# A change to a kernel

A Trainium2 kernel in raw Bass. Each change is traced through the code before it is run; then its result is given, and at the end why.

## The inputs

The reference program's inputs, by name, type and shape:

~~~text
x: float32 [4, 512, 256]
ctx_1024: float32 [4, 1601, 256]
L0_attn_Wq: float32 [256, 1024]
L0_attn_Wk: float32 [256, 1024]
L0_attn_Wv: float32 [256, 1024]
L0_attn_Wo: float32 [1024, 256]
L0_attn_bo: float32 [256]
L0_attn_rel_pos_bias: float32 [16, 256]
L0_xattn_Wq: float32 [256, 256]
L0_xattn_bq: float32 [256]
L0_xattn_Wkv: float32 [512, 256]
L0_xattn_bkv: float32 [512]
L0_xattn_q_gamma: float32 [16]
L0_xattn_k_gamma: float32 [16]
L0_ffn_classifier_weight: float32 [40, 256]
L0_ffn_e_score_correction_bias: float32 [40]
L0_ffn_gate_up_proj: float32 [40, 256, 256]
L0_ffn_down_proj: float32 [32, 256, 128]
~~~

## The kernel

This version passes the check below. Parts that the changes do not touch are left out, as marked.

~~~python
import math
from collections import namedtuple
from contextlib import ExitStack
import concourse.bass as bass
from concourse import mybir
F32 = mybir.dt.float32
F32R = mybir.dt.float32r
I32 = mybir.dt.int32
ALU = mybir.AluOpType
ACT = mybir.ActivationFunctionType
AX = mybir.AxisListType
P = 128
B, T, D = 4, 512, 256
KD = D // P
TT = T // P
H = 16
DH = 64
PAIRS = H // 2
HD = H * DH
BIAS_LEN = 256
MASKED = -1.0e30
M_KEYS = 1601
XD = D // H
E_ROUTED, E_ALL, TOP_K, INTER = 32, 40, 6, 128
ROUTE_SCALE = 2.5
TILES = B * TT
LN_EPS = 1e-5
RMS_EPS = 1.1920928955078125e-07
RSQRT_MAGIC = 0x5F3759DF
REGION = B * T
# ... lines 31 to 37 stand in the diff
class Chain:
    def __init__(self, eng, sem):
        self.eng, self.sem, self.n = eng, sem, 0
    def then_wait(self, ins):
        self.n += 1
        ins.then_inc(self.sem, 1)
        self.eng.wait_ge(self.sem, self.n)
def rsqrt(dve, chain, out, x, tmp, done=None):
    chain.then_wait(dve.tensor_scalar(out.bitcast(I32), x.bitcast(I32), -0.5, float(RSQRT_MAGIC),
                                      ALU.mult, ALU.add))
    for step in range(3):
        chain.then_wait(dve.scalar_tensor_tensor(out=tmp, in0=out, scalar=-0.5, in1=out,
                                                 op0=ALU.mult, op1=ALU.mult))
        chain.then_wait(dve.tensor_tensor(tmp, tmp, x, ALU.mult))
        last = dve.scalar_tensor_tensor(out=out, in0=tmp, scalar=1.5, in1=out,
                                        op0=ALU.add, op1=ALU.mult)
# ... lines 54 to 57 left out
def layernorm(dve, chain, out, x, tiles, stats, mean_var, var, rstd, tmp, done=None):
    for t in range(tiles):
        last = dve.bn_stats(stats[:, t, :], x[:, t, :])
    chain.then_wait(last)
    for t in range(tiles):
        last = dve.bn_aggr(mean_var[:, t, :], stats[:, t, :])
# ... lines 64 to 67 left out
        last = dve.tensor_scalar(out[:, t, :], x[:, t, :], mean_var[:, t, 0:1], rstd[:, t:t + 1],
                                 ALU.subtract, ALU.mult)
# ... lines 70 to 72 left out
def self_attention(nc, held, x, wq, wk, wv, wo, bo, bias_rev, ext_scratch, x1, rows, parts):
    STEPS = PAIRS * TT
    LAG_T = 2
    LAG_PV = 4
# ... lines 77 to 79 left out
    BIAS_W = T + P
    NORM_X_AT = 12
    LOAD_X_AT = 15
    ADD_BO_AT = 20
    LOAD_XN_AT = 27
    LOADS_AT = STEPS * B - 5
    HALVES_AT = STEPS * B + 3
    NORM_AT = STEPS * B + 5
    FIRST = 26 - STEPS
    LAST = STEPS * B + LOAD_X_AT + 1
    CLEARED = E_ROUTED * B * T // P // (STEPS * B)
# ... lines 91 to 98 left out
    def fills_of(s):
        b, i = divmod(s, STEPS)
# ... lines 101 to 103 left out
    for s in range(FIRST, LAST):
# ... lines 105 to 110 left out
    with ExitStack() as ctx:
# ... lines 112 to 115 left out
        def sem(name):
            return held.enter_context(nc.semaphore("sa_" + name))
        ident = sb("ident", [P, P])
# ... lines 119 to 122 left out
        toeplitz = sb("toeplitz", [P, H, T])
        x_sb = sb("x", [P, TT, D])
        xn = sb("xn", [P, TT, D])
        xt_hi = sb("xt_hi", [P, KD, T], F32R)
        xt_lo = sb("xt_lo", [P, KD, T], F32R)
        v_sb = sb("v", [P, TT, HD])
        q_hi = [sb(f"q_hi{i}", [P, T], F32R) for i in range(2)]
        q_lo = [sb(f"q_lo{i}", [P, T], F32R) for i in range(2)]
        k_hi = [sb(f"k_hi{i}", [P, T], F32R) for i in range(2)]
        k_lo = [sb(f"k_lo{i}", [P, T], F32R) for i in range(2)]
        probs = sb("probs", [P, SLOTS, T])
        pt = sb("pt", [P, 4 * PT_W + TT * P])
        ot = sb("ot", [P, OUTS, T])
# ... lines 136 to 140 left out
        neg_max = sb("neg_max", [P, 2 * STEPS])
        sums = sb("sums", [P, 2 * STEPS])
        recip = sb("recip", [P, 2 * STEPS])
        blank = sb("blank", [P, ROW])
# ... lines 145 to 180 left out
        filled = sem("filled")
# ... lines 182 to 184 left out
        def wait_out(eng, f):
            if act_out[f]:
                eng.wait_ge(fill_out_act, act_out[f])
            if dve_out[f]:
                eng.wait_ge(fill_out, dve_out[f])
        def tile_of(t):
            pair, rest = divmod(t, 2 * TT)
            r, a = divmod(rest, 2)
# ... lines 193 to 195 left out
        def pt_blocks(h, r):
            at = pt_at(h, 0, r)
            return pt[:, at:at + (r + 1) * PT_K].rearrange("p (k c) -> p k c", c=PT_K)[:, :, 0:P]
# ... lines 199 to 201 left out
        def value_step(s):
            pair, at = divmod(s - LAG_PV - (TT - 1), TT)
            return (pair, at) if 0 <= pair < PAIRS * B and at in (0, 2) else None
        def run_sync(sp, first_loads):
            sp.dma_start(xn[:], x[0].rearrange("(t p) d -> p t d", p=P)).then_inc(xn_in, 16)
            sp.dma_start(ext[:, P:P + BIAS_LEN], bias_rev).then_inc(bias_in, 16)
            for n, (r, w) in enumerate(zip(raw, (wq, wk, wv))):
# ... lines 209 to 214 left out
            def load_toeplitz(p):
                sp.dma_start(toeplitz[:, 2 * p:2 * p + 2, :],
                             bass.AP(ext_scratch.tensor, 2 * p * BIAS_W + 1,
                                     [[1, P], [BIAS_W, 2], [1, T]])).then_inc(toep_in[p], 16)
            load_toeplitz(0)
            sp.dma_start(x_sb[:], x[0].rearrange("(t p) d -> p t d", p=P)).then_inc(x_in, 16)
            sp.dma_start(bo_row[:], bo.partition_broadcast(P)).then_inc(bo_in, 16)
            def clear_rows(first, blocks):
                sp.dma_start(rows[1 + first * P:1 + (first + blocks) * P, :]
                             .rearrange("(n p) w -> p n w", p=P),
                             blank[:].unsqueeze(1).to_broadcast([P, blocks, ROW])).then_inc(filled, 16)
            for s in range(FIRST, LAST):
                b, i = divmod(s, STEPS)
                if 0 <= s < STEPS * B:
                    if s == 0:
# ... lines 230 to 238 stand in the diff
                        load_toeplitz(p)
                    sp.dma_start(wo_sb[:], wo.rearrange("(c p) n -> p c n", p=P)).then_inc(wo_in, 16)
                if s == LOADS_AT:
                    weights_used(sp)
                    first_loads(sp)
                if i == LOAD_XN_AT and b + 2 < B:
                    sp.wait_ge(fill_psum, fill_at["xt", b + 1, KD - 1] + 1)
                    sp.dma_start(xn[:], x[b + 2].rearrange("(t p) d -> p t d", p=P)).then_inc(xn_in, 16)
                if i == LOAD_X_AT and b >= 1:
                    sp.wait_ge(fill_out, dve_out[fill_at["y", b - 1, TT - 1]])
                    sp.dma_start(x1[b - 1].rearrange("(t p) d -> p t d", p=P), x_sb[:]
                                 ).then_inc(x1_out, 16)
                    if b < B:
# ... lines 252 to 258 stand in the diff
            pool.affine_select(out=ident[:], in_=ident[:], compare_op=ALU.not_equal, fill=1.0,
                               base=0, pattern=[[-1, P]], channel_multiplier=1
                               ).then_inc(ident_ready, 1)
            pool.memset(blank[:], 0.0).then_inc(blank_ready, 1)
            pool.wait_ge(bo_in, 16)
            for s in range(STEPS * B):
                b, i = divmod(s, STEPS)
                for t in (2 * s, 2 * s + 1):
                    h, r, w = tile_of(t)
                    col = t % (2 * STEPS)
                    pool.wait_ge(recip_ready, s + 1)
# ... lines 270 to 275 left out
        def run_tensor(pe):
            def product(out, parts, chunks):
                n = 0
                for c in range(chunks):
                    (a_hi, a_lo), (b_hi, b_lo) = parts(c)
# ... lines 281 to 284 left out
            def fill(this):
# ... lines 286 to 289 left out
                if kind == "xt":
                    pe.wait_ge(xn_ready, b + 1)
                    for t in range(TT):
                        last = pe.transpose(pf[f % 2][:, t * P:(t + 1) * P],
                                            xn[:, t, i * P:(i + 1) * P], ident[:])
                elif kind in ("q", "k"):
                    which = "qk".index(kind)
# ... lines 297 to 302 left out
                elif kind == "v":
                    half, t = divmod(i, TT)
# ... lines 305 to 317 left out
            def scores(s):
# ... lines 319 to 325 left out
                for n, (u, v) in enumerate(((q_hi, k_hi), (q_hi, k_lo), (q_lo, k_hi))):
# ... lines 327 to 332 left out
            def turn(t):
# ... lines 334 to 337 left out
                for k in range(r + 1):
                    last = pe.transpose(ptr[t % 2][:, k * P:(k + 1) * P],
                                        probs[:, t % SLOTS, k * P:(k + 1) * P], ident[:])
                last.then_inc(pt_psum, 1)
            def times_v(pair, first):
                b, p = divmod(pair, PAIRS)
# ... lines 344 to 349 left out
                for k in (first, first + 1):
                    for a in range(2):
                        h = 2 * p + a
                        last = pe.matmul(po[a * DH:(a + 1) * DH, k * P:T],
# ... lines 354 to 359 left out
            for s in range(FIRST, LAST):
                if 0 <= s < STEPS * B:
# ... lines 362 to 364 left out
                if 0 <= s - LAG_T < STEPS * B:
# ... lines 366 to 369 left out
        def run_scalar(act):
            def high(this):
# ... lines 372 to 379 left out
                elif kind == "v":
                    half, t = divmod(i, TT)
# ... lines 382 to 388 left out
            def exps(t):
                h, r, w = tile_of(t)
                i = t % (2 * STEPS)
# ... lines 392 to 395 left out
            for n, (r, hi) in enumerate(zip(raw, w_hi)):
# ... lines 397 to 402 left out
            for s in range(FIRST + 1, LAST):
                if 0 <= s < STEPS * B:
# ... lines 405 to 408 left out
                if 0 <= s - LAG_T < STEPS * B:
# ... lines 410 to 415 left out
        def run_vector(dve, first_halves, first_norm):
# ... lines 417 to 437 left out
            def biased(t):
                h, r, w = tile_of(t)
                i = t % (2 * STEPS)
                if t < 2 * STEPS and t % (2 * TT) == 0:
# ... lines 442 to 483 left out
            for n, (r, hi, lo) in enumerate(zip(raw, w_hi, w_lo)):
# ... lines 485 to 491 left out
            for s in range(FIRST + 1, LAST):
                b, i = divmod(s, STEPS)
                if 0 <= s < STEPS * B:
                    biased(2 * s)
                    biased(2 * s + 1)
                if 0 <= s - LAG_T < STEPS * B:
# ... lines 498 to 503 left out
                if 0 <= s < STEPS * B:
# ... lines 505 to 513 left out
                    dve.wait_ge(o_psum, pair + 1)
                    dve.tensor_copy(ot[:, pair % OUTS, :], po[:]).then_inc(ot_ready, 1)
                if s == HALVES_AT:
                    first_halves(dve)
                if s == NORM_AT:
                    first_norm(dve)
                if 0 <= b < B - 1 and 0 <= i - NORM_X_AT < 2 * TT + 4:
                    norm_x(b + 1, i - NORM_X_AT)
        def weights_used(eng):
            eng.wait_ge(fill_psum, fill_at["k", B - 1, PAIRS - 1] + 1)
        def finished(eng):
# ... lines 525 to 531 stand in the diff
def cross_attention(nc, held, finished, psum_left, x1, ctx_t, wq_t, bq, wkv_t, bkv, q_gamma, k_gamma, x2, cls_t, score_bias, rows,
                    picked, sent):
    SAFE = 40.0
    ROWS = 2 * XD
    QUADS = H // 4
    KT = -(-M_KEYS // P)
    GROUPS = [(0, 4), (4, 8), (8, 12), (12, KT)]
    KB_OF = [0, 1, 0, 2]
    SLOTS = QUADS * KT
    LAG_PV = 2
    RING = 6
    TURNED = 3
    Q_RING = 6
    SPAN = 402
    SPAN_AT = [0, 400, 800, M_KEYS - SPAN]
# ... lines 547 to 565 left out
    LOAD_X_AT = 15
# ... lines 567 to 570 left out
    ROUTED = B - 1
# ... lines 572 to 589 left out
    def quad(j):
        b, r = divmod(j, SLOTS)
# ... lines 592 to 604 left out
    act_out, dve_out, prepared, before = {}, {}, {}, {}
# ... lines 606 to 625 left out
    def fill_of(batch, kind, i):
        return fill_at[batch - 1, PLAN.index((kind, i))]
    with ExitStack() as ctx:
        def sb(name, shape, dt=F32):
            return ctx.enter_context(nc.sbuf_tensor("xa_" + name, shape, dt))
        def sem(name):
            return held.enter_context(nc.semaphore("xa_" + name))
# ... lines 633 to 647 left out
        ident = sb("ident", [P, P])
# ... lines 649 to 654 left out
        xt = sb("xt", [P, KD, T])
        place_i = sb("place_i", [P, ROUTED * TT, TOP_K], I32)
# ... lines 657 to 666 left out
        q_aug = [sb(f"q_aug{i}", [P, Q_RING, T], F32R) for i in range(2)]
        v_one[1] = sb("v_one1", [P, KT, H, XD + 1])
        probs = sb("probs", [P, RING, 2, T])
        q_shift = sb("q_shift", [P, QUADS, T], F32R)
        o_sb = sb("o", [P, T])
# ... lines 672 to 679 left out
        packed_area = k_area[:].rearrange("p n d -> p (n d)")[:, 0:ROUTED * TT * ROW]
        packed = packed_area.rearrange("p (t w) -> p t w", w=ROW)
        meta = packed[:, :, D:].rearrange("p t (a k) -> p t a k", k=TOP_K)
# ... lines 683 to 685 left out
        def piece(area, at, n):
            return area.rearrange("p c n -> p (c n)")[:, at:at + n]
        def by_expert(area, at):
            return piece(area, at, TT * E_ALL).rearrange("p (t e) -> p t e", e=E_ALL)
        def with_sentinels(area, at):
            return piece(area, at, TT * (E_ALL + 2)).rearrange("p (t e) -> p t e", e=E_ALL + 2)
# ... lines 692 to 695 left out
        at = ROUTED * TT * ROW
        cls = piece(k_area[:], at, KD * E_ALL).rearrange("p (c e) -> p c e", c=KD)
        bias_row = piece(k_area[:], at + 80, E_ALL)
        region_at = piece(k_area[:], at + 120, E_ALL)
        trash_at = piece(k_area[:], at + 160, ROUTED * TT * TOP_K).rearrange("p (t k) -> p t k", k=TOP_K)
# ... lines 701 to 706 left out
        banks = ctx.enter_context(nc.psum_tensor("xa_banks", [P, 8, 512], F32))
# ... lines 708 to 749 left out
        xr_in = [sem(f"xr_in{r}") for r in range(ROUTED)]
# ... lines 751 to 762 left out
        def wait_out(eng, f):
            if act_out[f]:
                eng.wait_ge(prep_out_act, act_out[f])
            if dve_out[f]:
                eng.wait_ge(prep_out, dve_out[f])
# ... lines 768 to 828 left out
        def run_gpsimd(pool, more_consts):
            chain = Chain(pool, pool_chain)
            def cut(batch, g):
                i, n, count = (CUTS * batch + g) % 2, cut_size(g), CUTS * batch + g
                pool.wait_ge(ctx_in[i], 16 * (count // 2 + 1))
                before_b, before_g = divmod(count - 2, CUTS)
# ... lines 835 to 878 left out
            def numbered(dst, pattern, base, channel):
                n = math.prod(count for _, count in pattern)
                chain.then_wait(pool.iota(numbers[:, 0:n], pattern=pattern, base=base,
                                          channel_multiplier=channel))
                made = numbers[:, 0:n]
                if len(pattern) == 2:
                    made = made.rearrange("p (a b) -> p a b", b=pattern[1][1])
                chain.then_wait(pool.tensor_copy(dst, made))
            def route_consts():
                pool.wait_ge(prep_psum, fill_of(B - 1, "kt", KT - 1) + 1)
                chain.then_wait(pool.memset(ones_f, 1.0))
                chain.then_wait(pool.tensor_copy(ones_r, ones_f))
                chain.then_wait(pool.affine_select(out=earlier_f, in_=ones_f, compare_op=ALU.is_gt, fill=0.0,
                                                   base=0, pattern=[[1, P]], channel_multiplier=-1))
                chain.then_wait(pool.tensor_copy(earlier_r, earlier_f))
# ... lines 894 to 900 stand in the diff
                if n % (TT * TOP_K) == 0:
                    pool.wait_ge(row_ready, t // TT + 1)
                pool.indirect_dma_start(
                    out=rows, out_offset=bass.IndirectOffsetOnAxis(ap=place_i[:, t, k:k + 1], axis=0),
                    in_=packed[:, t, :], in_offset=None).then_inc(sent[0], 16)
            pool.wait_ge(wkv_in, 16)
            chain.then_wait(pool.memset(ident[:], 0.0))
            chain.then_wait(pool.memset(xt[:, 0, 0:P], 0.0))
            pool.affine_select(out=ident[:], in_=ident[:], compare_op=ALU.not_equal, fill=1.0,
                               base=0, pattern=[[-1, P]], channel_multiplier=1
                               ).then_inc(const_ready, 1)
# ... lines 912 to 920 left out
            for b in range(-1, B + 1):
                nb = b + 1
                for s in slots_of(b):
# ... lines 924 to 943 left out
                    if b == B - 1 and s >= SEND_FROM:
                        while sends < min((s - SEND_FROM + 1) * SENDS_IN_16 // 16, ROUTED * TT * TOP_K):
# ... lines 946 to 951 left out
                    if s in NORM_K_AT:
                        norm_k(nb, NORM_K_AT.index(s))
# ... lines 954 to 965 left out
                    if s in CUT_Q_AT:
                        cut_q(nb, CUT_Q_AT.index(s))
            while sends < ROUTED * TT * TOP_K:
                send(sends)
                sends += 1
        def run_tensor(pe):
# ... lines 972 to 981 left out
            def turn_k(batch, c, bank):
                m = rows_of(c)
                pe.wait_ge(k_tok_ready, batch * KT + c + 1)
                for g in range(QUADS):
                    last = pe.transpose(banks[:, bank, g * P:g * P + m],
                                        k_tok[(batch * KT + c) % TURNED][0:m, 4 * g:4 * g + 4, :]
                                        .bitcast(F32).rearrange("p h d -> p (h d)"),
                                        ident[0:m, 0:m])
                return last
            def turn_x(batch, c, bank):
                pe.wait_ge(xn_ready, batch + 1)
                for t in range(TT):
                    last = pe.transpose(banks[:, bank, t * P:(t + 1) * P],
                                        xn[:, t, c * P:(c + 1) * P], ident[:])
# ... lines 996 to 1007 left out
            def turn_q(batch, n, bank):
                half, g, part = n // 4, n // 2 % 2, (q_hi, q_lo)[n % 2]
                pe.wait_ge(q_tok_ready, 2 * batch + half + 1)
                for t in range(TT):
                    last = pe.transpose(banks[:, bank, t * P:(t + 1) * P],
                                        part[:, t, g * P:(g + 1) * P].bitcast(F32), ident[:])
                return last
            def turn_heads(group, bank):
                for t in range(TT):
                    last = pe.transpose(banks[:, bank, t * P:(t + 1) * P],
                                        o_sb[:, t * P:(t + 1) * P], ident[:])
                return last
            def turn_row(r, c, bank):
                pe.wait_ge(xr_ready, r + 1)
                for t in range(TT):
                    last = pe.transpose(banks[:, bank, t * P:(t + 1) * P],
                                        packed[:, TT * r + t, c * P:(c + 1) * P], ident[:])
                return last
            def classify(r, bank):
                wait_out(pe, fill_at[next(at for at, step in ROUTE.items() if step == ("rx", r, 1))])
# ... lines 1028 to 1071 left out
            def scores(j, shifted):
# ... lines 1073 to 1076 left out
                parts = [q_aug[0][:, (4 * b + g) % Q_RING, :], q_aug[1][:, (4 * b + g) % Q_RING, :]]
                if shifted:
                    parts.append(q_shift[:, g, :])
                for k, q in enumerate(parts):
                    for i in range(4):
# ... lines 1082 to 1084 left out
                        last = pe.matmul(banks[0:m, 2 * ((n + i // 2) % 3) + i % 2, :], keys, q[rows, :],
                                         start=(k == 0), stop=(k == len(parts) - 1))
                        if i % 2 == 1 and k == len(parts) - 1:
# ... lines 1088 to 1103 left out
            def largest(b):
                if b >= 1:
                    pe.wait_ge(probs_ready, 2 * SLOTS * b)
                for n in range(2 * H * TT):
# ... lines 1108 to 1112 left out
                    for i in range(2):
                        at = SPAN_AT[2 * half + i]
                        for k in range(2):
                            last = pe.matmul(banks[:, 2 * (n % 2) + i, 0:SPAN],
                                             q_aug[k][rows, (4 * b + h // 4) % Q_RING, t * P:(t + 1) * P],
                                             k_aug[b % 2][rows, h // 4, at:at + SPAN],
                                             start=(k == 0), stop=(k == 1))
                    last.then_inc(max_psum, 1)
                for t in range(TT):
# ... lines 1122 to 1124 left out
                    for g in range(QUADS):
                        last = pe.transpose(banks[:, 4 + t % 2, g * P:(g + 1) * P],
                                            k_tok[t % 2][:, 4 * g:4 * g + 4, :]
                                            .bitcast(F32).rearrange("p h d -> p (h d)"), ident[:])
# ... lines 1129 to 1155 left out
        def run_scalar(act):
# ... lines 1157 to 1187 left out
            def high_first(s):
# ... lines 1189 to 1217 left out
                if s in CUT_Q_AT:
                    half, n = CUT_Q_AT.index(s), TT * H // 2
# ... lines 1220 to 1265 left out
        def run_vector(dve):
# ... lines 1267 to 1277 left out
            def rms_part(part, squares, total, out, tmp, done):
                if part == 0:
# ... lines 1280 to 1282 left out
                elif part == 1:
# ... lines 1284 to 1289 left out
            def rms_k(batch, g, part):
                lo, hi = GROUPS[g]
                m, n = rows_of(lo), (hi - lo) * H
                if part == 0:
                    dve.wait_ge(sq_ready, batch * KT + hi)
                if part == 1 and batch >= 1:
                    dve.wait_ge(k_tok_ready, (batch - 1) * KT + hi)
                rms_part(part, sq[0:m, sq_at(lo):sq_at(lo) + hi - lo, :].rearrange("p t (h d) -> p (t h) d", h=H),
# ... lines 1298 to 1351 left out
            def pack(r, f, ranks):
# ... lines 1353 to 1355 left out
                if r == ROUTED - 1:
# ... lines 1357 to 1366 left out
                chain.then_wait(dve.tensor_tensor(meta[:, tiles(r), 0, :], six[:, :, 0:TOP_K],
                                                  trash_at[:, tiles(r), :], ALU.min))
                dve.tensor_copy(place_i[:, tiles(r), :], meta[:, tiles(r), 0, :])
                dve.tensor_reduce(meta[:, tiles(r), 1, :], same, AX.X, ALU.add).then_inc(row_ready, 1)
# ... lines 1371 to 1457 left out
            def low_first(s):
# ... lines 1459 to 1473 left out
                if s in CUT_Q_AT:
                    half, n = CUT_Q_AT.index(s), TT * H // 2
# ... lines 1476 to 1483 left out
            for b in range(-1, B + 1):
# ... lines 1485 to 1490 left out
                for s in slots_of(b):
# ... lines 1492 to 1506 left out
                    for g, at in enumerate(RMS_AT):
                        if 0 <= s - at < 3:
                            rms_k(nb, g, s - at)
# ... lines 1510 to 1524 left out
        def through(eng):
            eng.wait_ge(x2_part, QUADS * B)
        def stored(eng):
            eng.wait_ge(xr_out, 16 * ROUTED)
        def sent_ready(eng):
            eng.wait_ge(row_ready, ROUTED)
        return (Programs(run_sync, run_gpsimd, run_tensor, run_scalar, run_vector), first_loads, first_halves,
                first_norm, Kept(x_sb, cls, bias_row, router_in, through, stored, sent_ready))
def experts(nc, held, kept, sent, x2, gate_up_p, down_p, rows, parts, picked, out):
    SENTINELS = 2
    LAST = B - 1
    HUGE = 3.0e38
    FAR = 1.0e6
    TO_TILES = 1.5 * 2 ** 23 * P
    ZEROS = 16
    X_RING = 6
    T_RING = 3
    H_RING = 3
# ... lines 1543 to 1549 stand in the diff
    ALONE = 12
    TOKENS_AT = {56: 0, 72: 1, 88: 2}
# ... lines 1552 to 1559 stand in the diff
        def skip(name, n=None):
            sb("skip_" + name, [P, (SKIPS[name] if n is None else n) // 4])
        def sem(name):
            return held.enter_context(nc.semaphore("mo_" + name))
        scores = sb("scores", [P, TT, E_ALL])
        ident = sb("ident", [P, P])
        ones = sb("ones", [P, P])
        ones_r = sb("ones_r", [P, P], F32R)
        earlier = sb("earlier", [P, P])
        earlier_r = sb("earlier_r", [P, P], F32R)
        numbers = sb("numbers", [P, E_ROUTED * TILES], I32)
        region_at = sb("region_at", [P, E_ALL])
        trash_at = sb("trash_at", [P, TT, TOP_K])
        spare_no = sb("spare_no", [P, TT, TOP_K])
        tile_no = sb("tile_no", [P, 1])
        spare_at = sb("spare_at", [P, N_TILES])
# ... lines 1576 to 1582 left out
        xt = sb("xt", [P, KD, T])
# ... lines 1584 to 1616 left out
        row_no = sb("row_no", [P, N_TILES])
        steer = sb("steer", [1, 2 * N_TILES], I32)
# ... lines 1619 to 1621 left out
        own = sb("own", [P, N_TILES, 2])
        dest = sb("dest", [P, N_TILES], I32)
        skip("end_rows", 64)
        w_all = sb("w_all", [P, E_ROUTED * (KD * 2 * INTER + D)])
        DOWN_AT = E_ROUTED * KD * 2 * INTER
        acc = sb("acc", [P, TT * LAST, D])
# ... lines 1628 to 1631 left out
        y = [sb(f"y{i}", [P, D]) for i in range(Y_RING)]
        hit = sb("hit", [P, 2, TOP_K])
        hits = sb("hits", [P, 2, 2, TOP_K])
        own_x = kept.x_sb
        banks = ctx.enter_context(nc.psum_tensor("mo_banks", [P, 8, 512], F32))
# ... lines 1637 to 1659 left out
        t_out = sem("t_out")
        gu_psum = sem("gu_psum")
        silu_ready = sem("silu_ready")
        h_ready = sem("h_ready")
        gu_ready = sem("gu_ready")
        y_psum = sem("y_psum")
        own_ready = sem("own_ready")
        y_ready = sem("y_ready")
        y_sent = [sem(f"y_sent{i}") for i in range(SCATTERS)]
        parts_in = [sem(f"parts_in{i}") for i in range(SUM_LOADS)]
        out_ready = sem("out_ready")
# ... lines 1671 to 1686 stand in the diff
            kept.through(sp)
            load_weights(sp, FIRST_WEIGHTS, E_ROUTED)
            for i in range(2):
                at = i * E_ROUTED // 2 * D
                sp.dma_start(w_all[:, DOWN_AT + at:DOWN_AT + at + E_ROUTED // 2 * D],
                             down_p[:, at:at + E_ROUTED // 2 * D]).then_inc(w_in, 16)
            kept.stored(sp)
            sp.wait_ge(sent[0], 16 * SENT_BEFORE)
            sp.wait_ge(steer_ready, 1)
            for t in range(N_TILES):
                if t == EARLY:
                    sp.wait_ge(sent[1], 16 * TT * TOP_K)
                if t in TOKENS_AT:
                    b = TOKENS_AT[t]
                    sp.dma_start(acc[:, TT * b:TT * (b + 1), :], x2[b].rearrange("(t p) d -> p t d", p=P)
                                 ).then_inc(acc_in, 16)
                if t >= X_RING:
                    sp.wait_ge(t_psum, t - X_RING + 1)
                    sp.wait_ge(own_ready, t - X_RING + 1)
                at = sp.value_load(steer[0:1, t:t + 1], min_val=1, max_val=IDLE)
# ... lines 1707 to 1722 stand in the diff
        def more_consts(pool):
            chain = Chain(pool, pool_chain)
            def numbered(dst, pattern, base, channel):
                n = math.prod(count for _, count in pattern)
                chain.then_wait(pool.iota(numbers[:, 0:n], pattern=pattern, base=base,
                                          channel_multiplier=channel))
                made = numbers[:, 0:n]
                if len(pattern) == 2:
                    made = made.rearrange("p (a b) -> p a b", b=pattern[1][1])
                chain.then_wait(pool.tensor_copy(dst, made))
            chain.then_wait(pool.memset(ident[:], 0.0))
            chain.then_wait(pool.affine_select(out=ident[:], in_=ident[:], compare_op=ALU.not_equal,
                                               fill=1.0, base=0, pattern=[[-1, P]], channel_multiplier=1))
            pool.memset(ones[:], 1.0).then_inc(const_ready, 1)
            pool.wait_ge(const_ready, 1)
            chain.then_wait(pool.tensor_copy(ones_r[:], ones[:]))
            chain.then_wait(pool.affine_select(out=earlier[:], in_=ones[:], compare_op=ALU.is_gt, fill=0.0,
                                               base=0, pattern=[[1, P]], channel_multiplier=-1))
            chain.then_wait(pool.tensor_copy(earlier_r[:], earlier[:]))
# ... lines 1742 to 1750 stand in the diff
            pool.memset(caps[:, 1:2], float(E_ROUTED - 1))
            pool.memset(first_row[:, 1:2], 0.0)
            pool.nop().then_inc(const_ready, 1)
        def early_tiles(pool):
            chain = Chain(pool, early_ready)
            late = is_late[:].to_broadcast([P, E_ROUTED])
            pool.memset(choice[:, :, E_ALL:], HUGE)
            for i in range(3):
                pool.memset(early_n[i][:, 0:ZEROS], 0.0)
                last = pool.memset(all_n[i][:, 0:ZEROS], 0.0)
            chain.then_wait(last)
            pool.tensor_copy(counted[:, 0, :], picked[:].bitcast(F32))
            chain.then_wait(pool.tensor_copy(meta[:, :, 2, :], spare_no[:]))
# ... lines 1764 to 1768 left out
            for i in range(5):
                at = ZEROS - 2 ** i
                chain.then_wait(pool.tensor_tensor(early_n[i % 2][:, ZEROS:], held[:, ZEROS:],
                                                   held[:, at:at + E_ROUTED], ALU.add))
                held = early_n[i % 2]
            filled = held[:, ZEROS:]
            chain.then_wait(pool.tensor_scalar(taken[:], filled, float(EARLY), None, ALU.min))
            chain.then_wait(pool.tensor_tensor(swap[:], taken[:], filled, ALU.add))
            chain.then_wait(pool.tensor_scalar(swap[:], swap[:], -1.0, float(EARLY), ALU.mult, ALU.add))
            chain.then_wait(pool.tensor_tensor(swap[:], swap[:], late, ALU.mult))
            chain.then_wait(pool.tensor_tensor(early_ends[:], swap[:], filled, ALU.add))
            chain.then_wait(pool.tensor_copy(swap[:], filled_n))
            chain.then_wait(pool.tensor_tensor(swap[:, 0:E_ROUTED - 1], swap[:, 0:E_ROUTED - 1], taken[:, 1:], ALU.add))
            chain.then_wait(pool.tensor_tensor(swap[:, 0:E_ROUTED - 1], swap[:, 0:E_ROUTED - 1],
                                               taken[:, 0:E_ROUTED - 1], ALU.subtract))
            chain.then_wait(pool.tensor_tensor(swap[:], swap[:], late, ALU.mult))
            chain.then_wait(pool.tensor_tensor(swap[:], swap[:], filled_n, ALU.subtract))
            chain.then_wait(pool.tensor_scalar(early_steps[:], swap[:], float(P), float(REGION), ALU.mult, ALU.add))
            chain.then_wait(pool.tensor_scalar(first_row[:, 0:1], taken[:, 0:1], -float(EARLY), None, ALU.add))
            chain.then_wait(pool.tensor_tensor(first_row[:, 0:1], first_row[:, 0:1], is_late[:], ALU.mult))
            chain.then_wait(pool.tensor_tensor(first_row[:, 0:1], first_row[:, 0:1], tile_no[:], ALU.add))
            chain.then_wait(pool.tensor_scalar(first_row[:, 0:1], first_row[:, 0:1], float(P), 1.0,
# ... lines 1791 to 1803 stand in the diff
            assert early_tiles(pool) == EARLY_STEPS
            pool.wait_ge(row_ready, 1)
            for n in range(TT * TOP_K):
                t, k = divmod(n, TOP_K)
                pool.indirect_dma_start(
                    out=rows, out_offset=bass.IndirectOffsetOnAxis(ap=place_i[:, t, k:k + 1], axis=0),
                    in_=packed[:, t, :], in_offset=None).then_inc(sent[1], 16)
                if n >= ALONE:
                    send_tile(pool, n - ALONE)
            for t in range(TT * TOP_K - ALONE, N_TILES):
                send_tile(pool, t)
        def run_tensor(pe):
            def keep_busy(n):
                for _ in range(n):
                    pe.matmul(banks[:, 3, 0:P], ident[:], ident[:], start=True, stop=True)
# ... lines 1819 to 1828 left out
            for c in range(KD):
                for t in range(TT):
                    last = pe.transpose(banks[:, c, t * P:(t + 1) * P], own_x[:, t, c * P:(c + 1) * P], ident[:])
# ... lines 1832 to 1854 left out
            pe.matmul(banks[:, 5, 0:2 * N_TILES], ones[:], diag[:].rearrange("p a t -> p (a t)"),
# ... lines 1856 to 1859 left out
            def turn_rows(t):
# ... lines 1861 to 1863 left out
                for c in range(KD):
                    last = pe.transpose(banks[:, t % 2, c * P:(c + 1) * P],
                                        xs[:, t % X_RING, c * P:(c + 1) * P], ident[:])
                last.then_inc(t_psum, 1)
            def front(t):
# ... lines 1869 to 1872 left out
                for half in range(2):
                    for c in range(KD):
                        at = c * 2 * INTER + half * INTER
                        last = pe.matmul(banks[:, 2 + t % 2, half * P:(half + 1) * P],
                                         gu[t % W_RING][:, at:at + INTER], xs_t[t % T_RING][:, c, :],
                                         start=(c == 0), stop=(c == KD - 1))
                last.then_inc(gu_psum, 1)
            def back(t, e):
# ... lines 1881 to 1883 left out
                pe.matmul(banks[:, 4 + t % 2, 0:D], hidden_t[t % H_RING][:],
                          w_all[:, bass.ds(e * D + DOWN_AT, D)],
                          start=True, stop=True).then_inc(y_psum, 1)
            chosen = []
            for t in range(AHEAD):
                turn_rows(t)
            for t in range(N_TILES + 2):
                if t < N_TILES:
                    chosen.append(pe.value_load(steer[0:1, N_TILES + t:N_TILES + t + 1],
                                                min_val=0, max_val=E_ROUTED - 1))
                    if t + AHEAD < N_TILES:
                        turn_rows(t + AHEAD)
# ... lines 1896 to 1909 stand in the diff
            act.activation(counts[:], banks[:, 2, 0:E_ROUTED], ACT.Copy).then_inc(early_out, 1)
            for c in range(KD):
                act.wait_ge(xt_psum, c + 1)
                act.activation(xt[:, c, :], banks[:, c, :], ACT.Copy).then_inc(xt_out, 1)
            act.wait_ge(shifted, 1)
            act.activation(scores[:], scores[:], ACT.Exp).then_inc(exp_ready, 1)
            act.wait_ge(const_ready, 2)
            act.activation(silu[0][:, 0:1], ident[:, 0:1], ACT.Silu)
            def copy_rows(t):
                act.wait_ge(t_psum, t + 1)
                if t >= T_RING:
# ... lines 1921 to 1923 left out
            def copy_weights(t):
                e = act.value_load(steer[0:1, N_TILES + t:N_TILES + t + 1], min_val=0, max_val=E_ROUTED - 1)
                if t >= W_RING:
                    act.wait_ge(gu_psum, t - W_RING + 1)
                act.activation(gu[t % W_RING][:], w_all[:, bass.ds(e * (KD * 2 * INTER), KD * 2 * INTER)], ACT.Copy
# ... lines 1929 to 1934 left out
            for t in range(N_TILES):
                if t + AHEAD < N_TILES:
# ... lines 1937 to 1942 left out
        def run_vector(dve):
            chain = Chain(dve, dve_chain)
            def normalise(t):
                return dve.tensor_scalar(packed[:, t, 0:D], own_x[:, t, :], mean_var[:, t, 0:1], rstd[:, t:t + 1],
# ... lines 1947 to 1949 left out
            for t in range(TT):
                last = dve.bn_stats(stats[:, t, :], own_x[:, t, :])
# ... lines 1952 to 1999 left out
            for i in range(5):
                at = ZEROS - 2 ** i
                chain.then_wait(dve.tensor_tensor(all_n[i % 2][:, ZEROS:], held[:, ZEROS:],
                                                  held[:, at:at + E_ROUTED], ALU.add))
# ... lines 2004 to 2015 left out
            dve.tensor_tensor(diag[:], ident[:].unsqueeze(1).to_broadcast([P, 2, P]),
# ... lines 2017 to 2021 left out
            dve.tensor_copy(steer[:], banks[0:1, 5, 0:2 * N_TILES]).then_inc(steer_ready, 1)
            chain.then_wait(dve.tensor_scalar(row_no[:], banks[:, 5, 0:N_TILES], tile_no[:], None, ALU.add))
# ... lines 2024 to 2038 left out
            chain.then_wait(dve.tensor_tensor(meta[:, :, 0, :], six[:, :, 0:TOP_K], trash_at[:], ALU.min))
            dve.tensor_copy(place_i[:], meta[:, :, 0, :])
            dve.tensor_reduce(meta[:, :, 1, :], same[:], AX.X, ALU.add).then_inc(row_ready, 1)
            def owned(t):
# ... lines 2043 to 2052 left out
                dve.tensor_tensor(dest[:, t:t + 2], own[:, t:t + 2, 1], spare_at[:, t:t + 2], ALU.max
# ... lines 2054 to 2060 left out
            def weigh(t):
                dve.wait_ge(y_psum, t + 1)
                if t >= Y_RING:
                    tile_landed(dve, t - Y_RING)
                dve.tensor_scalar(y[t % Y_RING][:], banks[:, 4 + t % 2, 0:D], own[:, t, 0:1], None, ALU.mult
                                  ).then_inc(y_ready, 1)
            for t in range(N_TILES):
                if t % 2 == 0:
                    owned(t)
                gate(t)
                if t >= 2:
                    weigh(t - 2)
            weigh(N_TILES - 2)
            weigh(N_TILES - 1)
            chain.then_wait(dve.tensor_reduce(zero_w[:], weights[:, :, E_ROUTED:], AX.X, ALU.add))
            for t in range(TT):
                last = dve.scalar_tensor_tensor(out=own_x[:, t, :], in0=packed[:, t, 0:D],
                                                scalar=zero_w[:, t:t + 1], in1=own_x[:, t, :],
# ... lines 2079 to 2097 stand in the diff
    ext_scratch = nc.dram_tensor("extended_bias", (H, T + P), F32).ap()
# ... lines 2099 to 2105 stand in the diff
               xbkv, q_gamma, k_gamma, x2, cls_t, score_bias, picked, (sent0, sent1), gate_up_p, down_p, out)
def layers(nc, x, wq, wk, wv, wo, bo, bias_rev, ext_scratch, x1, rows, parts, ctx_t, xwq_t, xbq, xwkv_t,
           xbkv, q_gamma, k_gamma, x2, cls_t, score_bias, picked, sent, gate_up_p, down_p, out):
    with ExitStack() as held:
        own, weights_used, finished, psum_left = self_attention(
            nc, held, x, wq, wk, wv, wo, bo, bias_rev, ext_scratch, x1, rows, parts)
        cross, first_loads, first_halves, first_norm, kept = cross_attention(
            nc, held, finished, psum_left, x1, ctx_t, xwq_t, xbq, xwkv_t, xbkv, q_gamma, k_gamma, x2, cls_t,
            score_bias, rows, picked, sent)
        mixed, first_weights, more_consts = experts(
            nc, held, kept, sent, x2, gate_up_p, down_p, rows, parts, picked, out)
# ... lines 2117 to 2142 left out
def kernel(**inputs):
# ... lines 2144 to 2172 left out
    args = [nc.dram_tensor(k, v.shape, mybir.dt.from_np(v.dtype), kind="ExternalInput").ap()
            for k, v in arrays.items()]
    out = nc.dram_tensor("out", (B, T, D), F32, kind="ExternalOutput").ap()
# ... lines 2176 to 2178 left out
~~~

## The check

Each version is built for the chip and then run in the instruction-level simulator with its race detector on. The run must end, and the outputs must be finite and agree with the reference within bounds. A version can fail by a data race, a semaphore race, a deadlock, NaN or inf, wrong values, a read of memory that it has not written, or a refusal by the build. The simulator fills memory that was never written with NaN and refuses most reads of bytes that still belong to an earlier tile.

## Change 1, to the kernel above

~~~diff
--- before.py
+++ after.py
@@ -31,7 +31,8 @@
 N_TILES = TILES * TOP_K + E_ROUTED
 IDLE = 1 + E_ROUTED * REGION
 TRASH = IDLE + P
-SPARE = N_TILES * P
+LANES = 4
+SPARE = P
 ROW = D + 3 * TOP_K
 Programs = namedtuple("Programs", "sync gpsimd tensor scalar vector")
 Kept = namedtuple("Kept", "x_sb cls bias_row router_in through stored sent_ready")
@@ -230,9 +231,9 @@
                         sp.wait_ge(blank_ready, 1)
                     sp.wait_ge(s_psum, 2 * s + 1)
                     clear_rows(CLEARED * s, CLEARED)
-                    if s < TILES * TOP_K:
-                        at = SPARE + s * P
-                        sp.dma_start(parts[at:at + P, :], blank[:, 0:D]).then_inc(filled, 16)
+                    if s < LANES * (1 + TILES):
+                        lane, n = divmod(s, 1 + TILES)
+                        sp.dma_start(parts[lane][n * P:(n + 1) * P, :], blank[:, 0:D]).then_inc(filled, 16)
                 if s == 0:
                     clear_rows(CLEARED * STEPS * B, 1)
                     for p in range(1, PAIRS):
@@ -252,7 +253,7 @@
                         sp.wait_ge(x1_out, 16 * b)
                         sp.dma_start(x_sb[:], x[b].rearrange("(t p) d -> p t d", p=P)).then_inc(x_in, 16)
             sp.wait_ge(x1_out, 16 * B)
-            sp.wait_ge(filled, 16 * (STEPS * B + 1 + TILES * TOP_K))
+            sp.wait_ge(filled, 16 * (STEPS * B + 1 + LANES * (1 + TILES)))
         def run_gpsimd(pool):
             pool.memset(ident[:], 0.0).then_inc(zeroed, 1)
             pool.wait_ge(zeroed, 1)
@@ -525,7 +526,7 @@
             eng.wait_ge(fill_psum, len(what))
             eng.wait_ge(fill_out, dve_out[-1])
             eng.wait_ge(x1_out, 16 * B)
-            eng.wait_ge(filled, 16 * (STEPS * B + 1 + TILES * TOP_K))
+            eng.wait_ge(filled, 16 * (STEPS * B + 1 + LANES * (1 + TILES)))
         def psum_left(eng):
             eng.wait_ge(fill_out, dve_out[-1])
         return Programs(run_sync, run_gpsimd, run_tensor, run_scalar, run_vector), weights_used, finished, psum_left
@@ -894,7 +895,7 @@
                 chain.then_wait(pool.memset(region_at[:, E_ROUTED:], FAR))
                 numbered(region_at[:, 0:E_ROUTED], [[REGION, E_ROUTED]], 1, 0)
                 numbered(trash_at, [[P * TOP_K, ROUTED * TT], [P, TOP_K]], TRASH, 1)
-                numbered(meta[:, :, 2, :], [[P * TOP_K, ROUTED * TT], [1, TOP_K]], SPARE, TOP_K)
+                numbered(meta[:, :, 2, :], [[1, ROUTED * TT], [0, TOP_K]], SPARE, TILES)
                 pool.nop().then_inc(route_const, 1)
             def send(n):
                 t, k = divmod(n, TOP_K)
@@ -1543,7 +1544,7 @@
     W_RING = 3
     Y_RING = 16
     SCATTERS = 8
-    SUM_LOADS = 8
+    SUM_LOADS = TILES // 2
     EARLY = 40
     AHEAD = 2
     SENT_BEFORE = LAST * TT * TOP_K
@@ -1552,8 +1553,9 @@
     FIRST_WEIGHTS = 22
     EARLY_STEPS = 24
     SKIPS = {"x": 4096, "to_send": 288 + 14 * D * 4}
-    SUMS_PE = [t for t in range(TILES - 1) if t % 3 == 1]
-    SUM_ORDER = sorted(range(TILES), key=lambda t: t + 2.5 if t in SUMS_PE else t)
+    CHUNK = 2
+    SUMS_PE = [1, 4]
+    SUM_ORDER = [0, 2, 1, 3, 5, 4, 6, 7]
     with ExitStack() as ctx:
         def sb(name, shape, dt=F32):
             return ctx.enter_context(nc.sbuf_tensor("mo_" + name, shape, dt))
@@ -1671,16 +1673,21 @@
         sum_psum = sem("sum_psum")
         out_done = sem("out_done")
         meta = packed[:, :, D:].rearrange("p t (a k) -> p t a k", k=TOP_K)
-        def tokens(t):
-            return own_x[:, t - TT * LAST, :] if t >= TT * LAST else acc[:, t, :]
+        def tokens(c):
+            t = CHUNK * c
+            chunk = own_x[:, t - TT * LAST:t - TT * LAST + CHUNK, :] if t >= TT * LAST else acc[:, t:t + CHUNK, :]
+            return chunk.rearrange("p t d -> p (t d)")
+        def part(c, lane, n=1):
+            at = (c * LANES + lane) * CHUNK * D
+            return w_all[:, at:at + n * CHUNK * D]
         def load_weights(sp, lo, hi):
             at, n = lo * KD * 2 * INTER, (hi - lo) * KD * 2 * INTER
             sp.dma_start(w_all[:, at:at + n], gate_up_p[:, at:at + n]).then_inc(w_in, 16)
         def first_weights(sp):
             load_weights(sp, 0, FIRST_WEIGHTS // 2)
             load_weights(sp, FIRST_WEIGHTS // 2, FIRST_WEIGHTS)
-        def parts_landed(eng, t):
-            eng.wait_ge(parts_in[t % SUM_LOADS], 16 * (t // SUM_LOADS + 1))
+        def parts_landed(eng, c):
+            eng.wait_ge(parts_in[c], 16 * LANES)
         def tile_landed(eng, t):
             eng.wait_ge(y_sent[t % SCATTERS], 16 * (t // SCATTERS + 1))
         def run_sync(sp):
@@ -1707,16 +1714,13 @@
                 sp.dma_start(xs[:, t % X_RING, :], rows[bass.ds(at, P), :]).then_inc(xs_in[t % X_RING], 16)
             for i in range(SCATTERS):
                 sp.wait_ge(y_sent[i], 16 * (N_TILES // SCATTERS))
-            for t in range(TILES):
-                at = SPARE + t * P * TOP_K
-                if t >= SUM_LOADS:
-                    parts_landed(sp, t - SUM_LOADS)
-                sp.dma_start(w_all[:, t * TOP_K * D:(t + 1) * TOP_K * D],
-                             parts[at:at + P * TOP_K, :].rearrange("(p k) d -> p (k d)", k=TOP_K)
-                             ).then_inc(parts_in[t % SUM_LOADS], 16)
+            for c in range(TILES // CHUNK):
+                for lane in range(LANES):
+                    sp.dma_start(part(c, lane), parts[lane][SPARE:, :].rearrange("(p t) d -> p (t d)", p=P)
+                                 [:, c * CHUNK * D:(c + 1) * CHUNK * D]).then_inc(parts_in[c], 16)
             out_v = out.rearrange("b (t p) d -> p (b t) d", p=P)
             for b in range(B):
-                sp.wait_ge(out_ready, 1 + max(SUM_ORDER.index(t) for t in range(TT * (b + 1))))
+                sp.wait_ge(out_ready, 1 + max(SUM_ORDER.index(c) for c in range(TT * (b + 1) // CHUNK)))
                 sp.dma_start(out_v[:, TT * b:TT * (b + 1), :],
                              own_x[:] if b == LAST else acc[:, TT * b:TT * (b + 1), :]).then_inc(out_done, 16)
             sp.wait_ge(out_done, 16 * B)
@@ -1742,9 +1746,9 @@
             chain.then_wait(pool.memset(region_at[:, E_ROUTED:], FAR))
             numbered(region_at[:, 0:E_ROUTED], [[REGION, E_ROUTED]], 1, 0)
             numbered(trash_at[:], [[P * TOP_K, TT], [P, TOP_K]], TRASH + TT * LAST * TOP_K * P, 1)
-            numbered(spare_no[:], [[P * TOP_K, TT], [1, TOP_K]], SPARE + TT * LAST * P * TOP_K, TOP_K)
+            numbered(spare_no[:], [[1, TT], [0, TOP_K]], SPARE + TT * LAST, TILES)
             numbered(tile_no[:], [[0, 1]], 0, 1)
-            numbered(spare_at[:], [[P, N_TILES]], 0, 1)
+            numbered(spare_at[:], [[0, N_TILES]], 0, 1)
             chain.then_wait(pool.tensor_scalar(is_late[:], tile_no[:], float(EARLY), None, ALU.is_ge))
             pool.tensor_scalar(late_rows[:], is_late[:], -float(P), None, ALU.mult)
             pool.memset(caps[:, 0:1], float(IDLE))
@@ -1791,13 +1795,13 @@
                                                ALU.mult, ALU.add))
             return chain.n
         def send_tile(pool, t):
-            if t >= SCATTERS:
-                tile_landed(pool, t - SCATTERS)
+            if t >= LANES:
+                tile_landed(pool, t - LANES)
             pool.wait_ge(own_ready, t + 1)
             pool.wait_ge(y_ready, t + 1)
             pool.indirect_dma_start(
-                out=parts, out_offset=bass.IndirectOffsetOnAxis(ap=dest[:, t:t + 1], axis=0),
-                in_=y[t % Y_RING][:], in_offset=None).then_inc(y_sent[t % SCATTERS], 16)
+                out=parts[t % LANES], out_offset=bass.IndirectOffsetOnAxis(ap=dest[:, t:t + 1], axis=0),
+                in_=y[t % Y_RING][:], in_offset=None, compute_op=ALU.add).then_inc(y_sent[t % SCATTERS], 16)
         def run_gpsimd(pool):
             kept.through(pool)
             kept.stored(pool)
@@ -1896,14 +1900,13 @@
                     front(t)
                 if t >= 2:
                     back(t - 2, chosen[t - 2])
-            for n, t in enumerate(SUMS_PE):
-                parts_landed(pe, t)
+            for n, c in enumerate(SUMS_PE):
+                parts_landed(pe, c)
                 if n >= 2:
                     pe.wait_ge(out_ready, SUM_ORDER.index(SUMS_PE[n - 2]) + 1)
-                for k in range(TOP_K):
-                    at = (t * TOP_K + k) * D
-                    last = pe.matmul(banks[:, n % 2, 0:D], ident[:], w_all[:, at:at + D],
-                                     start=(k == 0), stop=(k == TOP_K - 1))
+                for lane in range(LANES):
+                    last = pe.matmul(banks[:, n % 2, 0:CHUNK * D], ident[:], part(c, lane),
+                                     start=(lane == 0), stop=(lane == LANES - 1))
                 last.then_inc(sum_psum, 1)
         def run_scalar(act):
             act.wait_ge(early_psum, 1)
@@ -2079,19 +2082,17 @@
                                                 op0=ALU.mult, op1=ALU.add)
             chain.then_wait(last)
             dve.wait_ge(acc_in, 16 * LAST)
-            for t in SUM_ORDER:
-                if t in SUMS_PE:
-                    n = SUMS_PE.index(t)
+            for c in SUM_ORDER:
+                if c in SUMS_PE:
+                    n = SUMS_PE.index(c)
                     dve.wait_ge(sum_psum, n + 1)
-                    dve.tensor_tensor(tokens(t), banks[:, n % 2, 0:D], tokens(t), ALU.add
+                    dve.tensor_tensor(tokens(c), banks[:, n % 2, 0:CHUNK * D], tokens(c), ALU.add
                                       ).then_inc(out_ready, 1)
                     continue
-                parts_landed(dve, t)
-                k = w_all[:, t * TOP_K * D:(t + 1) * TOP_K * D]
-                chain.then_wait(dve.tensor_tensor(k[:, 0:3 * D], k[:, 0:3 * D], k[:, 3 * D:], ALU.add))
-                chain.then_wait(dve.tensor_tensor(k[:, 0:D], k[:, 0:D], k[:, D:2 * D], ALU.add))
-                chain.then_wait(dve.tensor_tensor(tokens(t), tokens(t), k[:, 2 * D:3 * D], ALU.add))
-                dve.tensor_tensor(tokens(t), tokens(t), k[:, 0:D], ALU.add).then_inc(out_ready, 1)
+                parts_landed(dve, c)
+                chain.then_wait(dve.tensor_tensor(part(c, 0, 2), part(c, 0, 2), part(c, 2, 2), ALU.add))
+                chain.then_wait(dve.tensor_tensor(part(c, 0), part(c, 0), part(c, 1), ALU.add))
+                dve.tensor_tensor(tokens(c), tokens(c), part(c, 0), ALU.add).then_inc(out_ready, 1)
         return Programs(run_sync, run_gpsimd, run_tensor, run_scalar, run_vector), first_weights, more_consts
 def decoder_layer(nc, x, ctx_t, wq, wk, wv, wo, bo, bias_rev, xwq_t, xbq, xwkv_t, xbkv, q_gamma,
                   k_gamma, cls_t, score_bias, gate_up_p, down_p, out):
@@ -2099,7 +2100,7 @@
     x1 = nc.dram_tensor("x1", (B, T, D), F32).ap()
     x2 = nc.dram_tensor("x2", (B, T, D), F32).ap()
     rows = nc.dram_tensor("rows", (TRASH + TILES * TOP_K * P, ROW), F32).ap()
-    parts = nc.dram_tensor("parts", (SPARE + B * T * TOP_K, D), F32).ap()
+    parts = [nc.dram_tensor(f"parts{i}", (SPARE + B * T, D), F32).ap() for i in range(LANES)]
     with nc.sbuf_tensor("picked", [P, E_ALL], F32R) as picked, nc.semaphore("sent0") as sent0, \
             nc.semaphore("sent1") as sent1:
         layers(nc, x, wq, wk, wv, wo, bo, bias_rev, ext_scratch, x1, rows, parts, ctx_t, xwq_t, xbq, xwkv_t,
~~~

### Trace

1. The hunks, in the diff's order.
- Constants: `LANES = 4` is new, and `SPARE` goes from `N_TILES * P` to `P` = 128.
- Clears in `run_sync` of `self_attention`: these now zero `parts[lane]`, 17 blocks per lane, and increment `filled`.
- Two `filled` waits take the new count.
- `meta[:, :, 2, :]` in `route_consts` gets a new destination number.
- `SUM_LOADS = TILES // 2`, `CHUNK = 2`, `SUMS_PE = [1, 4]`, and a literal `SUM_ORDER`.
- `tokens`, `part` and `parts_landed` are redefined by chunk.
- The final loads and the `out_ready` waits change in `run_sync` of `experts`.
- `spare_no` and `spare_at` get new patterns.
- `send_tile` waits for `t - LANES` and scatters with `compute_op=ALU.add`.
- The PE sum uses banks 0 and 1, 512 columns wide.
- The DVE sum is rewritten over `w_all`.
- `parts` becomes four DRAM tensors of `SPARE + B * T` rows.

2. Clears. TILES = 16, so each lane has 128 + 2048 = 2176 rows = 17 blocks. `if s < LANES * (1 + TILES)` admits s = 0..67, and the loop reaches STEPS * B = 8*4*4 = 128, so all of them run. s = 0 gives lane 0, rows 0:128. s = 16 gives lane 0, rows 2048:2176. s = 17 gives lane 1, n = 0. s = 67 gives lane 3, n = 16. Every row of every lane is zeroed, the spare rows included. An accumulate reads its destination, so this coverage matters, and it is complete.

3. Count of `filled`. There are 128 clears of `rows` in the loop, one extra, and 68 lane clears, so 197 DMAs. Both waits ask for 16 * (128 + 1 + 68), which is the same 197. The wait is on the total, so no partial mix of in-flight DMAs can meet it. It can be met and it covers every clear.

4. Are the clears ordered before Pool's first accumulate? SP itself passes `sp.wait_ge(filled, ...)` at the end of its self-attention program. Later it reaches the tile loop only after that, and its `xs` loads feed the matmuls whose products become `y`. Pool waits for `y_ready`, which depends on `y_psum`, which depends on those loads. So the full `filled` count precedes every `send_tile`, even without the omitted calls of `finished`.

5. Destination numbers. `[[1, ROUTED * TT], [0, TOP_K]], SPARE, TILES` gives 128 + 16p + t for t = 0..11, the same for all six k. `spare_no` gives 128 + 12 + 16p + t for t = 0..3. The smallest is 128 and the largest is 140 + 3 + 2032 = 2175, the last row of a lane. The iota counts stay 72, 24 and 128, so `numbers` needs no more space. All values are exact in fp32.

6. Does sharing one number among six k break the selection in `owned`? Its inner lines are left out. The printed tail takes `own[:, t:t + 2, 1]` and combines it with `spare_at` by `ALU.max`. The `hit` buffer is per k, and the places of a token differ by expert region, with `REGION` steps of 2048. A row therefore matches one k, and the selected number is that token's single number. As far as printed lines show, this stays right.

7. Unique indices within one scatter. The Trainium skill, in the page on DMA bandwidth and descriptors, warns that a repeated index in one accumulating scatter keeps only one addend. A tile holds rows of one expert region, and a token picks an expert at most once, so real destinations differ. An empty row has number 0 and takes `spare_at`, now `[[0, N_TILES]], 0, 1`, which is p in every column. These are 0..127, distinct by partition, and all below 128. No index repeats, even in an idle tile.

8. Two scatters that touch the same row. The same page says an accumulate beside another access of the same bytes loses updates unless the earlier semaphore is waited for. Spare row p and a token's row are now hit by many tiles. Tile t goes to `parts[t % LANES]`, so the previous user of that lane is t - 4. Trips:
- t = 0..3: four different tensors, no wait.
- t = 4: waits `y_sent[4-4]` >= 16, tile 0 landed, same lane 0.
- t = 64: waits `y_sent[60 % 8 = 4]` >= 16 * 8 = 128, tile 60.
- t = 127: waits `y_sent[3]` >= 16 * 16 = 256, tile 123.
Earlier tiles of the lane landed by induction. Same-lane accumulates are fully ordered by completion.

9. Can another tile's increments meet those waits? `y_sent[i]` serves t and t + 8. Tile t + 8 is issued after the wait for t + 4, which was issued after the wait for t. So only one DMA is in flight per semaphore. DVE's `tile_landed(dve, t - Y_RING)` asks for tile t - 16, and tile t - 8 follows its landing. The count is unambiguous, and the `y` ring stays protected. No cycle forms: landing depends on nothing later.

10. Is the accumulate legal? It is issued from Pool, the only place accumulate is allowed; source and destination are fp32, and each row is 1024 B. The destination is DRAM. This is an admitted form of scatter.

11. Final loads. SP waits for all eight `y_sent` at 16 * 16 = 256, hence for all 128 tiles. `parts[lane][SPARE:, :]` is 2048 rows, viewed as [128, 4096] with column t*256 + d of partition p at row 128 + 16p + t. That equals the number in step 5. Chunk c takes 512 columns, tiles 2c and 2c + 1. `part(7, 3)` ends at 32 * 512 = 16384, inside `w_all`'s 32 * 768 = 24576. The last weight reads precede the last `y`: PE's down product for tile 127 feeds `weigh`, and Activation's weight copy feeds `gu_psum`. Overwriting `w_all` is therefore ordered.

12. `parts_in[c]` has eight semaphores for eight chunks. Four DMAs increment each, and the wait is 16 * 4 = 64, the complete sum. Sharing is harmless because no waiter asks for less. The removed `parts_landed(sp, ...)` only kept two uses of one semaphore apart; now each is used for a single chunk.

13. PE sum. n = 0 is c = 1 in bank 0, n = 1 is c = 4 in bank 1; n >= 2 never occurs. 512 fp32 columns are 2048 B, exactly one bank, and the moving operand is 512 columns, at the limit. Start is set on lane 0, stop on lane 3, one group per bank. Could an old reader still hold bank 0 or 1? The copied rows of tile 127 precede its `y`, whose landing precedes the loads. DVE reads after `sum_psum` 1 and 2. The banks are free.

14. DVE sum. For c = 0: `part(c, 0, 2)` is columns 0:1024, added to `part(c, 2, 2)`, 1024:2048, giving lanes 0+2 and 1+3. `part(c, 0)` + `part(c, 1)` totals them. `tokens(c)` adds that. The first two carry `chain.then_wait`, so no same-engine stale read. c = 3 uses columns 6144:8192, disjoint from PE's chunks 1 (2048:4096) and 4 (8192:10240). `tokens(5)` is `acc[:, 10:12]`, `tokens(6)` is `own_x[:, 0:2]`, `tokens(7)` is `own_x[:, 2:4]`; no chunk straddles. Shapes match on all operands: [128, 1024] in the first add, [128, 512] in the other two. `acc_in` is waited for earlier.

15. Stores. SUM_ORDER = [0, 2, 1, 3, 5, 4, 6, 7]. b = 0 needs chunks 0, 1: indices 0, 2, wait 3. b = 1: wait 4. b = 2: chunk 4 at index 5, wait 6. b = 3: wait 8. Eight increments occur, in DVE order. Each wait covers its chunks.

16. Name changes. `parts` is a list indexed at all printed uses: clears, scatter, loads. Other uses of `tokens` or `parts` in left-out lines cannot be judged.

17. Weighing. The riskiest new access is the read-modify-write of `parts[t % LANES]`, both for its initial value and for overlap with tile t - 4. The 17-block clears close the first and `tile_landed(pool, t - LANES)` closes the second. No fault was found; the remaining doubt is the left-out inside of `owned` and the builder's view of the indirect accumulate. The forecast is that the version passes.

Verdict before the run: it passes the check (chance of passing: 86 in 100).

### Result

The version passed the check. It also gave the right result on a Trainium2 chip.

## Why change 1 passed

A near version deadlocked:

~~~text
DeadlockException: Deadlock detected!
simulate(): machine quiescent with 27 timeline(s) still parked — deadlock:
  core 0 I-26012: parked on SemWait { wait: SyncWait { sync_type: semaphore, id: 143, ant_name: Some("sa_filled"), wait_mode: sem_ge_imm, wait_value: Some(3600), wait_reg: None }, receive_overhead_ns: 4 }
  core 0 I-3169: parked on SemWait { wait: SyncWait { sync_type: semaphore, id: 143, ant_name: Some("sa_filled"), wait_mode: sem_ge_imm, wait_value: Some(3600), wait_reg: None }, receive_overhead_ns: 35 }
[cut]
~~~

From that version to this one:

~~~diff
--- before.py
+++ after.py
@@ -254,5 +254,5 @@
                         sp.dma_start(x_sb[:], x[b].rearrange("(t p) d -> p t d", p=P)).then_inc(x_in, 16)
             sp.wait_ge(x1_out, 16 * B)
-            sp.wait_ge(filled, 16 * (STEPS * B + 1 + TILES * TOP_K))
+            sp.wait_ge(filled, 16 * (STEPS * B + 1 + LANES * (1 + TILES)))
         def run_gpsimd(pool):
             pool.memset(ident[:], 0.0).then_inc(zeroed, 1)
@@ -527,5 +527,5 @@
             eng.wait_ge(fill_out, dve_out[-1])
             eng.wait_ge(x1_out, 16 * B)
-            eng.wait_ge(filled, 16 * (STEPS * B + 1 + TILES * TOP_K))
+            eng.wait_ge(filled, 16 * (STEPS * B + 1 + LANES * (1 + TILES)))
         def psum_left(eng):
             eng.wait_ge(fill_out, dve_out[-1])
~~~

The place that could most easily break is the total on `filled`. The clears that feed it shrank, while two waits elsewhere state the total by hand. `clear_rows(CLEARED * s, CLEARED)` runs 128 times and `clear_rows(CLEARED * STEPS * B, 1)` once. `if s < LANES * (1 + TILES):` now starts 68 clears of `parts[lane]`. That makes 197 DMAs of 16 increments, 3152 in all. Both waits read `16 * (STEPS * B + 1 + LANES * (1 + TILES))`, also 3152, so they are reachable and pass only when every clear has landed.

The near version kept `TILES * TOP_K` in both waits: 128 + 1 + 96 = 225, times 16 = 3600. The message shows exactly that `wait_value` on `sa_filled`, at I-26012 and I-3169. The semaphore stops 448 short. Those two instructions come from the waits of the diff; the message does not name their source lines. The deciding rule is from the code: a wait must not exceed the increments that can arrive.

The accumulating scatter holds too. The Trainium skill, in the page on DMA bandwidth and descriptors, has an accumulate wait for any earlier access of the same bytes. `tile_landed(pool, t - LANES)` waits for the lane's previous scatter.

The trace in hindsight. The forecast was right. Step 3 decided it: it counted 128, 1 and 68 clears and matched 197 against both waits, the very lines that hang the near version. Steps 5, 7 and 8 closed the shared destination numbers and the lane order. The counts and row numbers in steps 2 to 15 recompute to the same values. Step 6 rested on the left-out lines of `owned`, and step 4 on the left-out order in which the programs are joined. The result settles the two doubts left open in step 17: the selection gives right values, and the build accepts the indirect accumulate.

To carry over. When a change alters how many DMAs increment a semaphore, recount them over the loop bounds and compare the total with every wait that states it, including waits in other functions such as `finished`.
